# A change to a kernel

A Trainium2 kernel in raw Bass. Each change is traced through the code before it is run; then its result is given, and at the end why.

## The inputs

From the reference program:

~~~python
kernel_name = 'mk_gnn_resnorm_d4_gnn_r32_96f92c'
~~~

The reference program's inputs, by name, type and shape:

~~~text
x: float32 [50000, 128]
src: int32 [25000]
dst: int32 [25000]
edge_attr_128: float32 [25000, 128]
L0_gnn_W: float32 [128, 128]
L0_gnn_b: float32 [128]
L0_gnn_gamma: float32 [128]
L0_gnn_beta: float32 [128]
L1_gnn_weight: float32 [128, 128]
L1_gnn_bias: float32 [128]
L2_gnn_Wq: float32 [128, 128]
L2_gnn_bq: float32 [128]
L2_gnn_Wk: float32 [128, 128]
L2_gnn_bk: float32 [128]
L2_gnn_Wv: float32 [128, 128]
L2_gnn_bv: float32 [128]
L2_gnn_Wo: float32 [128, 128]
L2_gnn_bo: float32 [128]
L2_gnn_Wc: float32 [128, 8]
L2_gnn_bc: float32 [8]
L2_gnn_W1: float32 [128, 512]
L2_gnn_b1: float32 [512]
L2_gnn_W2: float32 [512, 128]
L2_gnn_b2: float32 [128]
L2_gnn_g1: float32 [128]
L2_gnn_be1: float32 [128]
L2_gnn_g2: float32 [128]
L2_gnn_be2: float32 [128]
L3_gnn_W: float32 [128, 128]
L3_gnn_b: float32 [128]
L3_gnn_alpha: float32 []
L3_gnn_gamma: float32 [128]
L3_gnn_beta: float32 [128]
~~~

## The kernel

This version passes the check below. Parts that the changes do not touch are left out, as marked.

~~~python
from contextlib import ExitStack
import concourse.bass as bass
from concourse import mybir
F32 = mybir.dt.float32
BF16 = mybir.dt.bfloat16
FP16 = mybir.dt.float16
I32 = mybir.dt.int32
ALU = mybir.AluOpType
ACT = mybir.ActivationFunctionType
AX = mybir.AxisListType
P = 128
D = 128
N = 50000
# ... lines 14 to 16 left out
T = 200
EP = T * P
SC = 4
RE = P - 2
ET = T * RE
TB = 100
GT = 4
EG = T // GT
NJ = 8
# ... lines 26 to 29 left out
EPS = 1e-5
BIG = 1.0e30
FAR = 1 << 20
def after(n, k=1):
    return n * k + k
class Ctx:
    def __init__(self, nc, stack):
        self.nc, self.stack = nc, stack
        self.sems = []
        self.dram = {}
    def sb(self, stack, name, shape, dt=F32):
        return stack.enter_context(self.nc.sbuf_tensor(name, shape, dt))
    def ps(self, stack, name, shape, dt=F32):
        return stack.enter_context(self.nc.psum_tensor(name, shape, dt))
    def sem(self, stack, name):
        return stack.enter_context(self.nc.semaphore(name))
def clear_semaphores(nc, sems):
    with nc.Block() as block:
        @block.gpsimd
        def _(pool):
            for s in sems:
                pool.sem_clear(s)
# ... lines 52 to 54 left out
def ids_phase(k):
    nc = k.nc
    with ExitStack() as st:
        rows = k.sb(st, "ids_rows_i", [TB, 2, 2, P], I32)
# ... lines 59 to 118 left out
        k.done = [padded, loaded, step, turned, stored]
        clear_semaphores(nc, k.done)
def constants_phase(k):
    nc = k.nc
    with ExitStack() as st:
# ... lines 124 to 157 left out
        clear_semaphores(nc, [made, step])
def count_phase(k):
    nc = k.nc
    with ExitStack() as st:
# ... lines 162 to 178 left out
        with nc.Block() as block:
            @block.sync
            def _(sp):
                for table in (k.agg, k.x3):
# ... lines 183 to 185 left out
            def _(dve):
# ... lines 187 to 200 left out
                for g in range(EG):
# ... lines 202 to 243 left out
        clear_semaphores(nc, [low_made, hot, used, step, based, rooted, filled])
def paced(eng, k, sem, value):
    eng.wait_ge(sem, value)
    eng.sem_inc(k.paces, 1)
LS = 5
US = 3
def rank_and_sum_phase(k, order, rows):
    nc = k.nc
    with ExitStack() as st:
# ... lines 253 to 261 left out
        eid = k.sb(st, "rank_eid", [P, T], I32)
# ... lines 263 to 274 left out
        in0, out0 = list(k.gather_base), list(k.scatter_base)
        for g in range(EG):
            k.gather_base[g % SC] += 16 * GT
        for g in range(EG):
            k.scatter_base[g % US] += 16 * GT
        def landed(g):
            return in0[g % SC] + g // SC * 16 * GT + 16 * GT
        def stored(g):
            return out0[g % US] + g // US * 16 * GT + 16 * GT
        with nc.Block() as block:
            @block.sync
            def _(sp):
# ... lines 287 to 297 left out
                pipeline(EG, (load_src, 0), (load_dst, 0))
            @block.gpsimd
            def _(pool):
                nc.gpsimd.iota(eid[:, :], pattern=[[P, T]], base=0, channel_multiplier=1).then_inc(s["numbered"], 1)
                def gather(g):
                    if g >= SC:
                        pool.wait_ge(k.gathered[g % SC], landed(g - SC))
                    for t in range(g * GT, (g + 1) * GT):
                        nc.gpsimd.indirect_dma_start(
                            out=rows[:, t, :], out_offset=None, in_=k.x,
                            in_offset=bass.IndirectOffsetOnAxis(ap=k.node_idx[:, 0, t:t + 1], axis=0))\
                            .then_inc(k.gathered[g % SC], 16)
                def scatter(g):
                    pool.wait_ge(s["copied"], (g + 1) * GT)
                    for j in range(GT):
                        t = g * GT + j
                        nc.gpsimd.indirect_dma_start(
                            out=k.agg, out_offset=bass.IndirectOffsetOnAxis(ap=order.last_idx[:, t:t + 1], axis=0),
                            in_=sums[:, g % US, j, :], in_offset=None, bounds_check=N - 1, oob_is_err=False)\
                            .then_inc(k.scattered[g % US], 16)
                pipeline(EG, (gather, 0), (scatter, 3))
                for g in range(EG - US, EG):
                    pool.wait_ge(k.scattered[g % US], stored(g))
            @block.vector
            def _(dve):
                dve.wait_ge(s["numbered"], 1)
                nc.vector.memset(load4[:, :, 3], 0)
                nc.vector.tensor_copy(load4[:, :, 2], eid[:, :])
# ... lines 326 to 362 left out
                def masks(n):
# ... lines 364 to 374 left out
                pipeline(T, (hots, 0), (twins, 0), (ranks, 3), (picks, 2), (masks, 2))
                dve.wait_ge(s["ranked"], T)
            @block.scalar
            def _(act):
# ... lines 379 to 390 left out
                def copy_sums(n):
                    g = n // GT
                    if g >= US:
                        act.wait_ge(k.scattered[g % US], stored(g - US))
# ... lines 395 to 397 left out
                def weigh(n):
                    g = n // GT
                    if n % GT == 0:
                        act.wait_ge(k.gathered[g % SC], landed(g))
# ... lines 402 to 407 left out
            def _(pe):
# ... lines 409 to 429 left out
                def sum_up(n):
# ... lines 431 to 444 left out
                pipeline(T, (add, 0), (look_up, 0), (lambda n: n + 1 < T and turn(n + 1), 0), (sum_up, LS))
        clear_semaphores(nc, list(s.values()))
def order_phase(k, order, tag):
    nc = k.nc
    sorted_ = order.payload is not None
    with ExitStack() as st:
        row4 = k.sb(st, tag + "_row4", [TB, 2, P, 4], I32)
# ... lines 452 to 458 left out
        with nc.Block() as block:
# ... lines 460 to 474 left out
            def _(dve):
                at = 0
                if sorted_:
# ... lines 478 to 486 left out
                    nc.vector.tensor_copy(order.eid[:, :], cols[:, 2, :]).then_inc(s["step"], 1)
# ... lines 488 to 505 left out
            def _(pe):
# ... lines 507 to 513 left out
                else:
                    pe.sem_inc(s["turned"], 1)
                pe.wait_ge(s["shifted"], 16)
                for b in range(2):
                    last = nc.tensor.transpose(pt[:, 3, b * TB:(b + 1) * TB], nxt[:, b, :], k.ident[0:TB, 0:TB])
                last.then_inc(s["turned"], 1)
# ... lines 520 to 527 stand in the diff
        row_b = k.sb(st, tag + "_row_b", [P, 2, GT, P])
        same = k.sb(st, tag + "_same", [P, 2, GT, P])
        cross = k.sb(st, tag + "_cross", [P, 2, GT, P])
        vals = k.sb(st, tag + "_vals", [P, 2, GT, D]) if weigh else None
        sums = k.sb(st, tag + "_sums", [P, SS, GT, D])
        acc = [k.ps(st, f"{tag}_acc{j}", [P, 512]) for j in range(GT)]
        if project is not None:
            turned_sb = k.sb(st, tag + "_turned_sb", [P, 2, GT, P])
            sent = k.sb(st, tag + "_sent", [P, SS, GT, D])
            pt = [k.ps(st, f"{tag}_pt{u}", [P, GT, P]) for u in range(2)]
            pp = [k.ps(st, f"{tag}_pp{u}", [P, GT, D]) for u in range(2)]
        else:
            sent = sums
        names = ["row_ready0", "row_ready1", "masks", "weighed", "summed", "copied", "turned", "turned_copied",
                 "projected", "project_copied", "rows_in0", "rows_in1", "rows_in2"]
        s = {x: k.sem(st, f"{tag}_{x}") for x in names}
        got, put = k.gathered, k.scattered
        in0, out0 = list(k.gather_base), list(k.scatter_base)
        if linear:
            got = [s[f"rows_in{u}"] for u in range(SS)]
        for u in range(SS):
            if not linear:
                k.gather_base[u] += (EG + SS - 1 - u) // SS * 16 * GT
            k.scatter_base[u] += (EG + SS - 1 - u) // SS * 16 * GT
        sems = list(s.values())
# ... lines 553 to 556 left out
        def stored(g):
            return out0[g % SS] + (g // SS + 1) * 16 * GT
        def also(engine):
            return {"sync": beside.sync_stages, "vector": beside.vector_stages, "scalar": beside.scalar_stages,
                    "tensor": beside.tensor_stages}[engine] if beside else ()
        with nc.Block() as block:
            @block.sync
            def _(sp):
                def load(g):
                    if g >= 2:
                        sp.wait_ge(s["masks"], g - 1)
                    sp.dma_start(row_b[:, g % 2, :, :].rearrange("p t e -> p (t e)"),
# ... lines 569 to 580 stand in the diff
                    beside.close_sync(sp)
            @block.gpsimd
            def _(pool):
                def gather(g):
# ... lines 585 to 588 left out
                    for j in range(GT):
                        t = g * GT + j
                        nc.gpsimd.indirect_dma_start(
                            out=rows[:, g % SS, j, :], out_offset=None, in_=table,
                            in_offset=bass.IndirectOffsetOnAxis(ap=index[:, t:t + 1], axis=0))\
                            .then_inc(got[g % SS], 16)
                def scatter(g):
# ... lines 596 to 599 left out
                    for j in range(GT):
                        t = g * GT + j
                        nc.gpsimd.indirect_dma_start(
# ... lines 603 to 608 stand in the diff
                    pipeline(EG, (gather, 0), (scatter, 2 if project is None else 3))
                for g in range(EG - SS, EG):
                    pool.wait_ge(put[g % SS], stored(g))
            @block.vector
            def _(dve):
                def masks(g):
# ... lines 615 to 621 left out
                    nc.vector.tensor_tensor(cross[:, u, :, :], row_b[:, u, :, :], prev,
                                            ALU.is_equal).then_inc(s["masks"], 1)
                def weighed(g):
                    dve.wait_ge(got[g % SS], landed(g))
                    weigh(dve, vals[:, g % 2, :, :], rows[:, g % SS, :, :], g).then_inc(s["weighed"], 1)
                if beside:
                    beside.open_vector(dve)
# ... lines 629 to 635 stand in the diff
                    if project is not None and g >= SS:
                        act.wait_ge(s["turned"], g - SS + 1)
                    elif g >= SS:
# ... lines 639 to 648 left out
                def copy_projected(g):
                    act.wait_ge(s["projected"], g + 1)
                    if g >= SS:
                        act.wait_ge(put[g % SS], stored(g - SS))
                    nc.scalar.activation(sent[:, g % SS, :, :], pp[g % 2][:, :, :], ACT.Copy)\
                        .then_inc(s["project_copied"], 1)
# ... lines 655 to 661 stand in the diff
            def _(pe):
                def sum_up(g):
                    u = g % 2
                    pe.wait_ge(s["masks"], g + 1)
# ... lines 666 to 695 left out
                        mm = nc.tensor.matmul(pp[g % 2][:, j, :], turned_sb[:, g % 2, j, :], project, start=False,
                                              stop=j == GT - 1, skip_group_check=True)
                    mm.then_inc(s["projected"], 1)
# ... lines 699 to 708 stand in the diff
        self.payload, self.eid = payload, eid
class Chain:
    def __init__(self, eng, sem, steps):
        self.eng, self.sem, self.steps = eng, sem, steps
# ... lines 713 to 738 left out
def node_rows(table, n, p, width=D):
    at = slice(n * P * NJ, n * P * NJ + p * NJ) if isinstance(n, int) else bass.ds(n * (P * NJ), P * NJ)
# ... lines 741 to 743 left out
class Linear:
    def __init__(self, k, st, tag, weight, bias=None, cols=NJ, out=None, spare=None):
        self.k, self.weight, self.bias, self.cols = k, weight, bias, cols
        banks = cols // 4
        self.turned_ps = spare or [k.ps(st, f"{tag}_tps{b}", [P, 4, P]) for b in range(banks)]
        self.out = out or [k.ps(st, f"{tag}_out{b}", [P, 4, D]) for b in range(banks)]
        self.turned_sb = k.sb(st, f"{tag}_tsb", [P, cols, P])
        self.turned = k.sem(st, tag + "_turned")
        self.copied = k.sem(st, tag + "_copied")
        self.made = k.sem(st, tag + "_made")
        self.free = k.sem(st, tag + "_free")
        self.sems = [self.turned, self.copied, self.made, self.free]
# ... lines 756 to 761 left out
    def copy(self, act, n, p):
# ... lines 763 to 781 left out
class Norm:
    STEPS = 4
    def __init__(self, k, st, tag, cols=NJ, eps=EPS, factor=1.0, slots=2, floor=None):
        self.k, self.cols, self.eps, self.factor, self.floor = k, cols, eps, factor, floor
        self.stats = k.sb(st, tag + "_stats", [P, slots, cols, 6])
        self.mean, self.gap, self.var, self.root, self.scale, self.shift = (
            k.sb(st, f"{tag}_{x}", [P, slots, cols]) for x in ("mean", "gap", "var", "root", "scale", "shift"))
        self.bias = k.sb(st, tag + "_bias", [P, 1])
        self.seen = k.sem(st, tag + "_seen")
        self.rooted = k.sem(st, tag + "_rooted")
        self.scaled = k.sem(st, tag + "_scaled")
        self.shifted = k.sem(st, tag + "_shifted")
        self.steps = k.sem(st, tag + "_steps")
        self.set = k.sem(st, tag + "_set")
        self.sems = [self.seen, self.rooted, self.scaled, self.shifted, self.steps, self.set]
# ... lines 797 to 799 left out
    def statistics(self, dve, n, u, p, rows):
        v, c, s = self.k.nc.vector, self.chain, self.stats
        mean, gap, var = self.mean[0:p, u, :], self.gap[0:p, u, :], self.var[0:p, u, :]
# ... lines 803 to 808 left out
        c.link(v.tensor_tensor(mean, s[0:p, u, :, 1], s[0:p, u, :, 4], ALU.add))
        c.link(v.tensor_tensor(gap, gap, gap, ALU.mult))
        v.tensor_scalar(mean, mean, 0.5, None, ALU.mult)
# ... lines 812 to 816 left out
        dve.sem_inc(self.seen, 1)
# ... lines 818 to 829 left out
    def normalise(self, dve, n, u, p, out, rows):
        self.invert(dve, n, u, p)
        for j in range(self.cols):
            ins = self.k.nc.vector.tensor_scalar(out[0:p, j, :], rows[0:p, j, :], self.mean[0:p, u, j:j + 1],
                                                 self.scale[0:p, u, j:j + 1], ALU.subtract, ALU.mult)
        return ins
    def negate(self, dve, n, u, p):
        self.invert(dve, n, u, p)
        self.k.nc.vector.scalar_tensor_tensor(self.shift[0:p, u, :], self.mean[0:p, u, :], -1.0,
# ... lines 839 to 845 left out
YS = 4
def moments_phase(k):
    nc = k.nc
    with ExitStack() as st:
        x = k.sb(st, "mom_x", [P, YS, NJ, D])
        agg = k.sb(st, "mom_agg", [P, YS, NJ, D])
# ... lines 852 to 855 left out
        mean = k.sb(st, "mom_mean", [P, 1])
# ... lines 857 to 866 left out
        s = {t: k.sem(st, "mom_" + t) for t in ["wloaded", "summed", "step", "pstep", "astep", "begun", "owned", "made",
                                               "used"] + [f"{c}_in{u}" for c in ("x", "agg") for u in range(YS)]
# ... lines 869 to 871 left out
        with nc.Block() as block:
            @block.sync
            def _(sp):
                def load(n):
# ... lines 876 to 881 left out
                    sp.dma_start(agg[0:p, u, :, :], node_rows(k.agg, n, p)).then_inc(s[f"agg_in{u}"], 16)
# ... lines 883 to 886 left out
                load(0)
# ... lines 888 to 890 left out
                pipeline(NG + 1, (lambda n: n and load(n), 0), (store, YS - 1))
# ... lines 892 to 894 left out
            def _(dve):
                nc.vector.memset(y[:, :, :, D:D + 1], 1.0).then_inc(s["begun"], 1)
                def make(n):
# ... lines 898 to 900 left out
                    for j in range(NJ):
                        ins = nc.vector.scalar_tensor_tensor(
                            y[0:p, u, j, 0:D], agg[0:p, u, j, :], k.dinv[0:p, n * NJ + j:n * NJ + j + 1],
# ... lines 904 to 911 left out
                c.link(nc.vector.tensor_copy(mean[:, :], cov[:, D:D + 1]))
                c.link(nc.vector.tensor_scalar(mean_b[:, :], k.ones[:, :], mean[:, 0:1], None, ALU.mult))
# ... lines 914 to 947 left out
            def _(pe):
# ... lines 949 to 960 left out
                pe.sem_inc(s["summed"], 1)
                pe.wait_ge(s["step"], 3)
                nc.tensor.transpose(tps[0:1, 0:P], mean[:, 0:1], k.ident[:, :]).then_inc(s["pstep"], 1)
# ... lines 964 to 971 left out
        clear_semaphores(nc, list(s.values()))
def load_constants(k, names):
    nc = k.nc
    with ExitStack() as st:
# ... lines 976 to 982 left out
        clear_semaphores(nc, [got])
def split_biases(k, st, tag, biases, parts=None):
# ... lines 985 to 988 left out
    with ExitStack() as inner:
# ... lines 990 to 1014 left out
        clear_semaphores(nc, [step])
    return parts
CS = 4
def send_payloads(k, pool):
    def sent(g):
        return k.scatter_base[RF + g % 2] + g // 2 * 16 * GT + 16 * GT
    for g in range(EG):
        if g >= 2:
            pool.wait_ge(k.scattered[RF + g % 2], sent(g - 2))
        for t in range(g * GT, (g + 1) * GT):
            k.nc.gpsimd.indirect_dma_start(
                out=k.sorted4[:, :], out_offset=bass.IndirectOffsetOnAxis(ap=k.rank[:, t:t + 1], axis=0),
                in_=k.payload[:, t, :], in_offset=None).then_inc(k.scattered[RF + g % 2], 16)
    for g in range(EG - 2, EG):
        pool.wait_ge(k.scattered[RF + g % 2], sent(g))
def capsules_phase(k):
    nc = k.nc
    with ExitStack() as st:
        w1 = k.sb(st, "cap_w1", [P, D])
        b1 = k.sb(st, "cap_b1", [3, D])
        load_constants(k, [(w1[:, :], k.a["L1_gnn_weight"]), (b1[:, :], k.a["L1_gnn_bias"].partition_broadcast(3))])
# ... lines 1036 to 1049 left out
        with nc.Block() as block:
            @block.sync
            def _(sp):
                def load(n):
# ... lines 1054 to 1070 left out
                pipeline(NG + 1, (store_cap, 9), (store_x1, 5), (load, 0))
# ... lines 1072 to 1118 left out
            def _(act):
                def copy(what, tps, out):
# ... lines 1121 to 1155 left out
                pipeline(NG + 1, (copy("conv", conv_tps, conv_t), 0),
                         (lambda n: norm.square_root(act, n, n % CS, tail(n)), 1), (copy("caps", caps_tps, caps_t), 2),
# ... lines 1158 to 1195 left out
        clear_semaphores(nc, norm.sems + list(s.values()))
class Wide:
    def __init__(self, k, st):
        self.id_col = k.sb(st, "w_id", [P, T])
        self.own, self.far, self.last = (k.sb(st, "w_" + x, [P, T], I32) for x in ("own", "far", "last"))
def wide_order_phase(k, wide):
    nc = k.nc
    with ExitStack() as st:
        row4 = k.sb(st, "wo_row4", [TB, 2, RE, 4], I32)
        next4 = k.sb(st, "wo_next4", [TB, 2, RE, 4], I32)
# ... lines 1206 to 1241 left out
                v.tensor_copy(row3[:, :, 2, 0:RE], next4[:, :, :, 0]).then_inc(s["rows"], 1)
# ... lines 1243 to 1293 left out
        clear_semaphores(nc, list(s.values()))
RT = 2 * GT
RU = T // RT
RF = 3
def pipeline(units, *stages):
    for m in range(units + max(lag for _, lag in stages)):
        for stage, lag in stages:
            if 0 <= m - lag < units:
                stage(m - lag)
def routing_phase(k, wide, steps):
    nc = k.nc
    with ExitStack() as st:
        def sb(name, shape, dt=F32):
            return k.sb(st, "ro_" + name, shape, dt)
# ... lines 1308 to 1321 left out
        names = (["blank", "rows0", "rows1", "paired", "product", "weighed", "valued", "mask_made", "mask_kept0",
# ... lines 1323 to 1325 left out
                  "inverse", "scored", "sent"]
                 + [f"{x}_in{u}" for x in ("mask", "far", "both") for u in range(RF)])
        s = {x: k.sem(st, "ro_" + x) for x in names}
        sems = list(s.values())
        in0, out0 = list(k.gather_base), list(k.scatter_base)
        for u in range(2):
            s[f"got{u}"] = k.gathered[u]
            k.gather_base[u] += (RU + 1 - u) // 2 * 32 * RT
        for u in range(RF):
            s[f"put{u}"] = k.scattered[u]
            k.scatter_base[u] += (RU + RF - 1 - u) // RF * 16 * RT
        own, sent = y, far
# ... lines 1338 to 1348 left out
        def end_pieces(n):
            cuts = sorted({tile(n, 0), min(max(tile(n, 0), TB), tile(n, RT)), tile(n, RT)})
            return list(zip(cuts, cuts[1:]))
# ... lines 1352 to 1354 left out
        with nc.Block() as block:
            @block.sync
            def _(sp):
# ... lines 1358 to 1373 left out
                def keep(n):
                    u = n % RF
                    sp.wait_ge(s["mask_made"], n + 1)
                    sp.dma_start(k.masks[n], flat(mask[:, u, :, :])).then_inc(s[f"mask_kept{u}"], 16)
# ... lines 1378 to 1384 left out
                def load(step):
                    def load_masks(n):
# ... lines 1387 to 1389 left out
                        sp.dma_start(flat(mask[:, u, :, :]), k.masks[n]).then_inc(s[f"mask_in{u}"], 16)
# ... lines 1391 to 1405 left out
                for step in range(1, steps + 1):
                    masks, pairs = load(step)
                    if step > 1:
                        for n in range(RF):
                            masks(n)
                    hand(step - 1)
                    if step == 1:
                        for n in range(RF):
                            masks(n)
                    if step < steps:
                        pairs(0)
                        pipeline(RU, (lambda n: masks(n + RF) if n + RF < RU else None, 0),
# ... lines 1418 to 1421 left out
            def _(pool):
                def gather(n):
# ... lines 1424 to 1429 left out
                    for j in range(RT):
                        t = tile(n, j)
                        for rows, column in ((far[real, u, j, :], wide.far), (own[real, n % 2, j, :], wide.own)):
                            nc.gpsimd.indirect_dma_start(
                                out=rows, out_offset=None, in_=k.layer1_halves,
                                in_offset=bass.IndirectOffsetOnAxis(ap=column[real, t:t + 1], axis=0))\
# ... lines 1436 to 1449 left out
                def scatter(n):
                    u = n % RF
                    pool.wait_ge(s["sent"], n + 1)
# ... lines 1453 to 1459 left out
                for u in range(RF):
                    pool.wait_ge(s[f"put{u}"], k.scatter_base[u])
            @block.vector
            def _(dve):
# ... lines 1464 to 1526 left out
                def send(n):
                    g, u, w = (steps - 1) * RU + n, n % RF, n % 2
                    dve.wait_ge(s["inverse"], g + 1)
                    if n >= RF:
                        dve.wait_ge(s[f"put{u}"], out0[u] + n // RF * 16 * RT)
                    v.tensor_tensor(by_head(sent[real, u, :, :]), by_head(y[real, w, :, :]),
                                    per_head(inv[real, w, :], RE), ALU.mult).then_inc(s["sent"], 1)
                pipeline(RU, (measure(steps), 0), (send, 1))
            @block.scalar
            def _(act):
# ... lines 1537 to 1556 left out
                def squares(step):
                    def stage(n):
                        g, w = (step - 1) * RU + n, n % 2
                        act.wait_ge(s["summed"], g + 1)
                        if step == steps and n >= 2:
                            act.wait_ge(s["sent"], n - 1)
# ... lines 1563 to 1569 left out
                def inverse(step):
                    def stage(n):
# ... lines 1572 to 1579 left out
                        if step == steps and n >= 2:
                            act.wait_ge(s["sent"], n - 1)
# ... lines 1582 to 1639 left out
        clear_semaphores(nc, sems)
# ... lines 1641 to 1644 left out
def attention_weights_phase(k, stack):
# ... lines 1646 to 1650 left out
    with ExitStack() as st:
# ... lines 1652 to 1682 left out
        clear_semaphores(nc, list(s.values()))
        split_biases(k, st, "aw_bias", [b[:, 0, :], b[:, 1, :], b[:, 2, :], bc[:, :], bo[:, :]],
                     k.qkv_parts + [k.bc_parts, k.bo_parts])
def scores_phase(k, o):
    nc = k.nc
    C = 2 * GT
    with ExitStack() as st:
        rows = k.sb(st, "sc_rows", [P, SC, C, 2 * D])
# ... lines 1691 to 1706 left out
        in0 = list(k.gather_base)
        for u in range(SC):
            k.gather_base[u] += (EG + SC - 1 - u) // SC * 32 * GT
        full = E // (GT * P)
        assert full % 2 == 0 and full + 2 == EG
        def run(*stages):
            pipeline(EG, *((lambda g, f=f: f(g, g // 2, g % 2, P), lag) for f, lag in stages))
        with nc.Block() as block:
            @block.sync
            def _(sp):
                edge_attr = k.a["edge_attr_128"]
                def load(g, i, u, p):
                    sp.wait_ge(s["attr_free"], g + 1)
                    if not isinstance(g, int) or g < full:
                        at = slice(g * (GT * P), (g + 1) * (GT * P)) if isinstance(g, int) else bass.ds(g * (GT * P), GT * P)
# ... lines 1722 to 1730 left out
                    else:
                        sp.sem_inc(s[f"attr{u}"], 16)
                def put(g, i, u, p):
                    sp.wait_ge(s["value"], g + 2)
                    at = slice(g * (GT * P), (g + 1) * (GT * P)) if isinstance(g, int) else bass.ds(g * (GT * P), GT * P)
# ... lines 1736 to 1738 left out
                for u in range(2):
                    sp.sem_inc(s[f"value_put{u}"], 16)
                run((load, 0), (put, 3))
                for u in range(2):
                    sp.wait_ge(s[f"value_put{u}"], 16 * (EG // 2) + 16)
            @block.gpsimd
            def _(pool):
                for g in range(EG):
                    if g >= SC:
                        pool.wait_ge(s["added"], g - SC + 1)
                    for c in range(2):
                        for j in range(GT):
                            t = g * GT + j
                            nc.gpsimd.indirect_dma_start(
                                out=rows[:, g % SC, c * GT + j, :], out_offset=None, in_=k.layer1,
                                in_offset=bass.IndirectOffsetOnAxis(ap=k.node_idx[:, c, t:t + 1], axis=0))\
                                .then_inc(k.gathered[g % SC], 16)
            @block.vector
            def _(dve):
# ... lines 1758 to 1760 left out
                dve.sem_inc(s["scored"], 1)
                def add(g, i, u, p):
                    q = g % SC
                    dve.wait_ge(k.gathered[q], in0[q] + (g // SC + 1) * 32 * GT)
# ... lines 1765 to 1770 left out
                def score(g, i, u, p):
# ... lines 1772 to 1778 left out
                    nc.vector.tensor_tensor(k.scores[:, slice(g * GT, g * GT + GT) if isinstance(g, int) else bass.ds(g * GT, GT), :],
# ... lines 1780 to 1784 left out
            def _(act):
                def copy(g, i, u, p):
# ... lines 1787 to 1797 left out
                act.sem_inc(s["copied"], 1)
                act.sem_inc(s["value"], 1)
                run((values, 2), (copy, 1), (lambda g, i, u, p: norm.square_root(act, g, u, p), 0))
            @block.tensor
            def _(pe):
                pe.sem_inc(s["made"], 1)
                pe.sem_inc(s["attr_free"], 2)
                def turn(g, i, u, p):
# ... lines 1806 to 1814 left out
                    pe.sem_inc(s["attr_free"], 1)
# ... lines 1816 to 1833 left out
        clear_semaphores(nc, norm.sems + list(s.values()))
def softmax_phase(k, o):
    nc = k.nc
    with ExitStack() as st:
        def sb(name, shape, dt=F32):
            return k.sb(st, "sm_" + name, shape, dt)
# ... lines 1840 to 1859 left out
        with nc.Block() as block:
# ... lines 1861 to 1877 left out
            def _(dve):
# ... lines 1879 to 1965 left out
                dve.sem_inc(s["unpacked"], 1)
# ... lines 1967 to 1997 left out
        clear_semaphores(nc, list(s.values()))
class SecondInput:
    def __init__(self, k, st):
        self.k = k
        def sb(name, shape):
            return k.sb(st, "si_" + name, shape)
        self.b2 = sb("b2", [P, D])
        self.both = sb("both", [P, 2, NJ, 2 * D])
        self.xin, self.x2, self.rest = (sb(x, [P, 2, NJ, D]) for x in ("xin", "x2", "rest"))
        load_constants(k, [(self.b2[:, :], k.a["L2_gnn_b2"].partition_broadcast(P))])
        self.norm = Norm(k, st, "si_norm")
        names = ["ready0", "ready1", "added", "x2_made", "rest_made", "x2_put0", "x2_put1", "rest_put0", "rest_put1"]
        self.s = {x: k.sem(st, "si_" + x) for x in names}
        self.sems = list(self.s.values()) + self.norm.sems
        self.sync_stages = (self.load, 0), (self.store, 4)
        self.vector_stages = (self.negate, 2), (self.add, 1), (self.double, 3)
        self.scalar_stages = (self.root, 1), (self.normalise, 2)
        self.tensor_stages = ()
    def load(self, n):
        s, sp, u = self.s, self.k.nc.sync, n % 2
# ... lines 2018 to 2024 left out
        s, sp, u = self.s, self.k.nc.sync, n % 2
# ... lines 2026 to 2072 left out
            act.wait_ge(s[f"x2_put{u}"], n // 2 * 16)
        self.norm.normalise_on_act(act, n, u, p, self.x2[:, u, :, :], self.xin[:, u, :, :]).then_inc(s["x2_made"], 1)
    def open_tensor(self, pe):
# ... lines 2076 to 2082 stand in the diff
    with ExitStack() as st:
        def sb(name, shape):
            return k.sb(st, "tf_" + name, shape)
# ... lines 2086 to 2088 left out
        x2, msum, rest = (sb(x, [P, TL, NJ, D]) for x in ("x2", "msum", "rest"))
        xm, xn, x3in, x3 = (sb(x, [P, 2, NJ, D]) for x in ("xm", "xn", "x3in", "x3"))
        x_t = sb("x_t", [P, 2, NJ, P])
# ... lines 2092 to 2098 stand in the diff
        h_ps = [k.ps(st, f"tf_h_ps{b}", [P, 4 * P]) for b in range(NB)]
        o_ps = [k.ps(st, f"tf_o_ps{b}", [P, 4, D]) for b in range(2)]
        names = (["xm_made", "rest_made", "normed", "turned", "x_copied", "hidden_made", "bent", "out_made", "x3_added",
# ... lines 2102 to 2104 left out
        load_constants(k, [(w1[:, :], a["L2_gnn_W1"]),
                           (w2[:, :, :], a["L2_gnn_W2"].rearrange("(b p) d -> p b d", p=P)),
                           (g2[:, :], a["L2_gnn_g2"].rearrange("(p r) -> p r", r=1)),
                           (be2[:, :], a["L2_gnn_be2"].rearrange("(p r) -> p r", r=1))]
# ... lines 2109 to 2115 stand in the diff
            return in0[g % XS] + g // XS * 16 * GT + 16 * GT
        def sent(g):
            return out0[g % RF] + g // RF * 16 * GT + 16 * GT
        def nth(n):
            return n // TL * 16 + 16
        with nc.Block() as block:
            @block.sync
            def _(sp):
                def load(n):
# ... lines 2125 to 2132 left out
                def store(n):
                    sp.wait_ge(s["x3_made"], n + 1)
                    sp.dma_start(node_rows(k.x3, n, tail(n)), x3[0:tail(n), n % 2, :, :]).then_inc(s[f"stored{n % 2}"], 16)
                def landed(n):
                    sp.wait_ge(s[f"stored{n % 2}"], n // 2 * 16 + 16)
                    sp.sem_inc(s["landed"], 1)
                sp.dma_start(last_id[:, :], by_src.id_row[0:EP].rearrange("(r g e) -> r g e", r=1, e=GT * P)[:, :, GT * P - 1],
                             allow_slow_non_contiguous=True).then_inc(s["last_in"], 16)
                pipeline(NG + 1, (load, 0), (store, 4), (landed, 5))
            @block.gpsimd
            def _(pool):
                pool.wait_ge(s["indexed"], 1)
                def fetch(g):
                    if g >= XS:
                        pool.wait_ge(k.scattered[(g - XS) % RF], sent(g - XS))
                    blocks = pool.value_load(unit[0:1, 1, g:g + 1], min_val=1, max_val=NG + 1)
                    paced(pool, k, s["landed"], blocks)
                    for j in range(GT):
                        t = g * GT + j
                        nc.gpsimd.indirect_dma_start(
                            out=edge_x[:, g % XS, j, :], out_offset=None, in_=k.x3,
                            in_offset=bass.IndirectOffsetOnAxis(ap=src_idx[:, t:t + 1], axis=0))\
                            .then_inc(k.gathered[g % XS], 16)
                def send(g):
                    pool.wait_ge(k.gathered[g % XS], fetched(g))
                    for j in range(GT):
                        t = g * GT + j
# ... lines 2160 to 2167 stand in the diff
                v = nc.vector
                for norm in norms:
                    norm.prepare(dve)
                v.tensor_scalar(src_idx[:, :], by_src.id_col[:, :], float(N - 1), None, ALU.min)
# ... lines 2172 to 2210 left out
            def _(act):
# ... lines 2212 to 2228 left out
                def finish(n):
# ... lines 2230 to 2232 left out
                    norms[1].normalise_on_act(act, n, u, p, x3[:, u, :, :], x3in[:, u, :, :]).then_inc(s["x3_made"], 1)
# ... lines 2234 to 2237 left out
            def _(pe):
# ... lines 2239 to 2261 left out
                def put_out(n):
# ... lines 2263 to 2265 left out
                    for h in range(2):
                        pe.wait_ge(s["bent"], n * (2 * NB) + (h + 1) * NB)
                        for j in range(4):
                            for b in range(NB):
                                mm = nc.tensor.matmul(o_ps[h][0:p, j, :], hidden[:, h, b, j * P:j * P + p], w2[:, b, :],
                                                      start=b == 0, stop=b == NB - 1)
# ... lines 2272 to 2277 stand in the diff
        self.k = k
        def sb(name, shape):
            return k.sb(st, "op_" + name, shape)
        self.w, self.w_t, self.bias, self.beta = sb("w", [P, D]), sb("w_t", [P, D]), sb("bias", [P, D]), sb("beta", [P, D])
        self.gamma, self.mix, self.floor = sb("gamma", [P, D]), sb("mix", [P, 4]), sb("floor", [P, NCOL])
        self.x3, self.part, self.own, self.shifted = (sb(x, [P, 2, NJ, D]) for x in ("x3", "part", "own", "shifted"))
        load_constants(k, [(self.w[:, :], a["L3_gnn_W"]), (self.bias[:, :], a["L3_gnn_b"].partition_broadcast(P)),
                           (self.gamma[:, :], a["L3_gnn_gamma"].partition_broadcast(P)),
                           (self.beta[:, :], a["L3_gnn_beta"].partition_broadcast(P)),
                           (self.mix[:, 0:1], a["L3_gnn_alpha"].partition_broadcast(P))])
        mix, bias, w_t, floor = self.mix, self.bias, self.w_t, self.floor
        with ExitStack() as inner:
            w_ps = k.ps(inner, "op_w_ps", [P, 512])
            s = {x: k.sem(inner, "op_" + x) for x in ("w_turned", "w_step", "w_exp")}
            with nc.Block() as block:
                @block.vector
                def _(dve):
                    v = nc.vector
                    c = Chain(dve, s["w_step"], 7)
                    c.begin(0)
                    c.link(v.tensor_tensor(floor[:, :], k.degree[:, :], k.degree[:, :], ALU.mult))
                    c.link(v.tensor_scalar(floor[:, :], floor[:, :], EPS, None, ALU.mult))
                    dve.wait_ge(s["w_exp"], 1)
                    c.link(v.tensor_scalar(mix[:, 1:2], mix[:, 1:2], 1.0, None, ALU.add))
                    c.link(v.reciprocal(mix[:, 2:3], mix[:, 1:2]))
                    c.link(v.tensor_scalar(mix[:, 3:4], mix[:, 2:3], -1.0, 1.0, ALU.mult, ALU.add))
                    c.link(v.tensor_scalar(bias[:, :], bias[:, :], mix[:, 2:3], None, ALU.mult))
                    dve.wait_ge(s["w_turned"], 1)
                    c.link(v.tensor_scalar(w_t[:, :], w_ps[:, 0:D], mix[:, 2:3], None, ALU.mult))
                    c.end()
                @block.scalar
                def _(act):
                    nc.scalar.activation(mix[:, 1:2], mix[:, 0:1], ACT.Exp, scale=-1.0).then_inc(s["w_exp"], 1)
                @block.tensor
                def _(pe):
                    nc.tensor.transpose(w_ps[:, 0:D], self.w[:, :], k.ident[:, :]).then_inc(s["w_turned"], 1)
            clear_semaphores(nc, list(s.values()))
    def begin(self, st):
# ... lines 2316 to 2320 left out
        self.sems = list(self.s.values()) + self.conv.sems
        self.sync_stages = (self.load, 0), (self.store, 3)
        self.vector_stages = (self.mix_in, 1), (self.finish, 2)
        self.scalar_stages = (self.copy, 1),
        self.tensor_stages = (self.turn, 1), (self.product, 1)
    def load(self, n):
        s, sp, u = self.s, self.k.nc.sync, n % 2
# ... lines 2328 to 2333 left out
        sp.dma_start(self.x3[0:tail(n), u, :, :], node_rows(self.k.x3, n, tail(n))).then_inc(s[f"ready{u}"], 16)
    def store(self, n):
        s, sp, u = self.s, self.k.nc.sync, n % 2
# ... lines 2337 to 2347 left out
    def open_vector(self, dve):
        dve.sem_inc(self.conv.free, 1)
    def mix_in(self, n):
# ... lines 2351 to 2358 left out
        dve.scalar_tensor_tensor(self.part[0:p, u, :, :], self.x3[0:p, u, :, :], self.mix[0:p, 3:4], wide(self.bias),
# ... lines 2360 to 2362 left out
        dve.tensor_tensor(self.shifted[0:p, u, :, :], self.x3[0:p, u, :, :], wide(self.beta),
# ... lines 2364 to 2367 left out
    def finish(self, n):
# ... lines 2369 to 2380 left out
        dve.sem_inc(self.conv.free, 1)
    def open_scalar(self, act):
        act.sem_inc(self.conv.copied, 1)
    def copy(self, n):
        if n <= NG:
            self.conv.copy(self.k.nc.scalar, n, tail(n))
    def open_tensor(self, pe):
        pe.sem_inc(self.conv.made, 1)
    def turn(self, n):
        pe, u = self.k.nc.tensor, n % 2
        if n <= NG:
            pe.wait_ge(self.s[f"ready{u}"], n // 2 * 16 + 16)
            self.conv.turn(pe, n, tail(n), self.x3[:, u, :, :])
# ... lines 2394 to 2396 left out
ML = 3
def mean_layer_phase(k, own_part, out):
    nc = k.nc
    with ExitStack() as st:
        def sb(name, shape):
            return k.sb(st, "ml_" + name, shape)
        agg, own, shifted = (sb(x, [P, ML, NJ, D]) for x in ("agg", "own", "shifted"))
        z, scaled, total, res = (sb(x, [P, 2, NJ, D]) for x in ("z", "scaled", "total", "res"))
        norms = [Norm(k, st, "ml_norm0", floor=own_part.floor), Norm(k, st, "ml_norm1")]
        conv = Linear(k, st, "ml_conv", own_part.w_t[:, :])
        names = (["z_made", "normed", "gained", "added", "res_made", "stored0", "stored1"]
                 + [f"{x}_in{u}" for x in ("agg", "own", "shifted") for u in range(ML)])
# ... lines 2409 to 2411 left out
        with nc.Block() as block:
            @block.sync
            def _(sp):
                def load(tile, table, what, free):
# ... lines 2416 to 2424 left out
                pipeline(NG + 1, (load(agg, k.agg, "agg", conv.turned), 0), (load(own, k.own, "own", s["z_made"]), 0),
                         (load(shifted, k.shifted, "shifted", s["added"]), 2), (store, 5))
# ... lines 2427 to 2429 left out
            def _(pool):
                def gain(n):
                    u, p = n % 2, tail(n)
                    pool.wait_ge(s["normed"], n + 1)
                    nc.gpsimd.tensor_tensor(scaled[0:p, u, :, :], scaled[0:p, u, :, :],
                                            own_part.gamma[0:p, :].unsqueeze(1).broadcast_to([p, NJ, D]),
# ... lines 2436 to 2438 left out
            def _(dve):
# ... lines 2440 to 2442 left out
                dve.sem_inc(conv.free, 1)
                def gather_up(n):
# ... lines 2445 to 2454 left out
                    dve.sem_inc(conv.free, 1)
# ... lines 2456 to 2470 left out
            def _(act):
                act.sem_inc(conv.copied, 1)
# ... lines 2473 to 2484 left out
                pipeline(NG + 1, (lambda n: conv.copy(act, n, tail(n)), 0), (normalise, 2), (finish, 4), (root(0), 1),
                         (root(1), 3))
            @block.tensor
            def _(pe):
                pe.sem_inc(conv.made, 1)
                def turn(n):
                    pe.wait_ge(s[f"agg_in{n % ML}"], nth(n))
                    conv.turn(pe, n, tail(n), agg[:, n % ML, :, :])
                pipeline(NG + 1, (turn, 0), (lambda n: conv.product(pe, n, tail(n)), 0))
        clear_semaphores(nc, [x for norm in norms for x in norm.sems] + conv.sems + list(s.values()))
ROUTING_STEPS = 4
def build(nc, a, out):
# ... lines 2497 to 2499 left out
    with ExitStack() as st:
        k.paces = k.sem(st, "paces")
        k.gather_base, k.scatter_base = [0] * SC, [0] * (RF + 2)
        k.gathered = [k.sem(st, f"gathered{u}") for u in range(SC)]
        k.scattered = [k.sem(st, f"scattered{u}") for u in range(RF + 2)]
        k.src_row = nc.dram_tensor("src_row", (EP + 1,), F32, kind="Internal").ap()
        k.dst_row = nc.dram_tensor("dst_row", (EP + 1,), F32, kind="Internal").ap()
        k.sorted4 = nc.dram_tensor("sorted4", (EP, 4), I32, kind="Internal").ap()
        k.sorted_row = nc.dram_tensor("sorted_row", (EP + 1,), F32, kind="Internal").ap()
        k.agg = nc.dram_tensor("agg", (N, D), F32, kind="Internal").ap()
        k.layer1 = nc.dram_tensor("layer1", (N, 2 * D), F32, kind="Internal").ap()
        k.layer1_halves = k.layer1.rearrange("n (c d) -> (n c) d", c=2)
        k.masks = nc.dram_tensor("masks", (RU, P, RT * RE), F32, kind="Internal").ap()
        k.far = nc.dram_tensor("far", (RU, P, RT * D), F32, kind="Internal").ap()
        k.both = nc.dram_tensor("both", (RU, P, RT * D), F32, kind="Internal").ap()
        k.values = nc.dram_tensor("values", (EP, D + NH), F32, kind="Internal").ap()
        k.msum = nc.dram_tensor("msum", (N, D), F32, kind="Internal").ap()
        k.edge_rows = nc.dram_tensor("edge_rows", (EP, D), F32, kind="Internal").ap()
        k.y = nc.dram_tensor("y", (N, D), F32, kind="Internal").ap()
        k.x3 = nc.dram_tensor("x3", (N, D), F32, kind="Internal").ap()
        k.own = nc.dram_tensor("own", (N, D), F32, kind="Internal").ap()
        k.shifted = nc.dram_tensor("shifted", (N, D), F32, kind="Internal").ap()
# ... lines 2522 to 2539 left out
        k.before = k.sb(st, "before", [P, P])
# ... lines 2541 to 2543 left out
        k.node_idx = k.sb(st, "node_idx", [P, 2, T], I32)
# ... lines 2545 to 2551 left out
        k.rank = k.sb(st, "rank", [P, T], I32)
        k.payload = k.sb(st, "payload", [P, T, 4], I32)
        by_dst = Order(k.dst_row, k.id_col[:, 0, 1, :], k.sb(st, "d_prev", [P, T]), k.sb(st, "d_last", [P, T], I32))
        by_src = Order(k.sorted_row, k.sb(st, "s_id", [P, T]), k.sb(st, "s_prev", [P, T]),
                       k.sb(st, "s_last", [P, T], I32), k.sorted4, k.sb(st, "s_eid", [P, T], I32))
        constants_phase(k)
        ids_phase(k)
        with ExitStack() as filling:
            x_src = k.sb(filling, "x_src", [P, T, D])
            order_phase(k, by_dst, "ord_d")
            count_phase(k)
            rank_and_sum_phase(k, by_dst, x_src)
        moments_phase(k)
        capsules_phase(k)
        order_phase(k, by_src, "ord_s")
# ... lines 2567 to 2575 left out
        scores_phase(k, by_dst)
        softmax_phase(k, by_dst)
        def by_head(dve, out, rows, g):
            return nc.vector.tensor_tensor(
                out.rearrange("p t (h d) -> p t h d", h=NH), rows[:, :, 0:D].rearrange("p t (h d) -> p t h d", h=NH),
                rows[:, :, D:D + NH].unsqueeze(3).broadcast_to([P, GT, NH, HD]), ALU.mult)
        with ExitStack() as second:
# ... lines 2583 to 2593 stand in the diff
    "L3_gnn_" + x for x in "W b alpha gamma beta".split()]
def kernel(**inputs):
    import numpy as _np
# ... lines 2597 to 2609 left out
~~~

## The check

Each version is built for the chip and then run in the instruction-level simulator with its race detector on. The run must end, and the outputs must be finite and agree with the reference within bounds. A version can fail by a data race, a semaphore race, a deadlock, NaN or inf, wrong values, a read of memory that it has not written, or a refusal by the build. The simulator fills memory that was never written with NaN and refuses most reads of bytes that still belong to an earlier tile.

## Change 1, to the kernel above

~~~diff
--- before.py
+++ after.py
@@ -520,8 +520,9 @@
         clear_semaphores(nc, list(s.values()))
 SS = 3
 def segment_sum_phase(k, order, table, width, index, dest, tag, weigh, project=None, bias=None,
-                      beside=None):
+                      beside=None, late=None):
     linear = index is None
+    ahead = AHEAD if late else 0
     nc = k.nc
     with ExitStack() as st:
         rows = k.sb(st, tag + "_rows", [P, SS, GT, width])
@@ -569,12 +570,14 @@
                                  order.id_row[g * (GT * P):(g + 1) * (GT * P)].partition_broadcast(P))\
                       .then_inc(s[f"row_ready{g % 2}"], 16)
                 def load_rows(g):
+                    if g == 0 and late:
+                        sp.wait_ge(late.done, 1)
                     if g >= SS:
                         sp.wait_ge(s["summed"], (g - SS + 1) * GT)
                     sp.dma_start(rows[:, g % SS, :, :], table[g * (GT * P):(g + 1) * (GT * P), :]
                                  .rearrange("(t p) d -> p t d", p=P)).then_inc(got[g % SS], 16)
                 if linear:
-                    pipeline(EG, (load, 0), (load_rows, 0), *also("sync"))
+                    pipeline(EG, (load, ahead), (load_rows, ahead), *also("sync"))
                 else:
                     pipeline(EG, (load, 0), *also("sync"))
                 if beside:
@@ -603,6 +606,8 @@
                             out=dest, out_offset=bass.IndirectOffsetOnAxis(ap=order.last_idx[:, t:t + 1], axis=0),
                             in_=sent[:, g % SS, j, :], in_offset=None, bounds_check=N - 1, oob_is_err=False)\
                             .then_inc(put[g % SS], 16)
+                if late:
+                    late.issue(pool)
                 if linear:
                     pipeline(EG, (scatter, 0))
                 else:
@@ -629,7 +634,7 @@
                 if weigh:
                     pipeline(EG, (masks, 0), (weighed, 0), *also("vector"))
                 else:
-                    pipeline(EG, (masks, 0), *also("vector"))
+                    pipeline(EG, (masks, ahead), *also("vector"))
             @block.scalar
             def _(act):
                 def copy(g):
@@ -655,7 +660,7 @@
                 if beside:
                     beside.open_scalar(act)
                 if project is None:
-                    pipeline(EG, (copy, 0), *also("scalar"))
+                    pipeline(EG, (copy, ahead), *also("scalar"))
                 else:
                     pipeline(EG, (copy_turned, 1), (copy_projected, 2), (copy, 0), *also("scalar"))
             @block.tensor
@@ -699,10 +704,10 @@
                 if beside:
                     beside.open_tensor(pe)
                 if project is None:
-                    pipeline(EG, (sum_up, 0), *also("tensor"))
+                    pipeline(EG, (sum_up, ahead), *also("tensor"))
                 else:
                     pipeline(EG, (turn, 1), (product, 2), (sum_up, 0), *also("tensor"))
-        clear_semaphores(nc, sems + (beside.sems if beside else []))
+        clear_semaphores(nc, sems + (beside.sems if beside else []) + ([late.done] if late else []))
 class Order:
     def __init__(self, id_row, id_col, prev_col, last_idx, payload=None, eid=None):
         self.id_row, self.id_col, self.prev_col, self.last_idx = id_row, id_col, prev_col, last_idx
@@ -2076,7 +2081,9 @@
         pass
 TL = 3
 XS = 4
-def transformer_phase(k, by_src):
+LATE = 8
+AHEAD = 8
+def transformer_phase(k, by_src, src_idx):
     nc = k.nc
     a = k.a
     NB = 4
@@ -2092,7 +2099,6 @@
         edge_x = sb("edge_x", [P, XS, GT, D])
         last_id = sb("last_id", [1, EG])
         unit = k.sb(st, "tf_unit", [1, 2, EG], I32)
-        src_idx = k.sb(st, "tf_src_idx", [P, T], I32)
         hidden = sb("hidden", [P, 2, NB, 4 * P])
         norms = [Norm(k, st, f"tf_norm{m}") for m in range(2)]
         x_ps = [k.ps(st, f"tf_x_ps{b}", [P, 4, P]) for b in range(2)]
@@ -2109,7 +2115,7 @@
                        + [(b1[:, b:b + 1], a["L2_gnn_b1"][b * P:(b + 1) * P].rearrange("(p r) -> p r", r=1))
                           for b in range(NB)])
         in0, out0 = list(k.gather_base), list(k.scatter_base)
-        for g in range(EG):
+        for g in range(EG - LATE):
             k.gather_base[g % XS] += 16 * GT
             k.scatter_base[g % RF] += 16 * GT
         def fetched(g):
@@ -2160,8 +2166,8 @@
                         nc.gpsimd.indirect_dma_start(
                             out=k.edge_rows, out_offset=bass.IndirectOffsetOnAxis(ap=by_src.eid[:, t:t + 1], axis=0),
                             in_=edge_x[:, g % XS, j, :], in_offset=None).then_inc(k.scattered[g % RF], 16)
-                pipeline(EG, (fetch, 0), (send, 2))
-                for g in range(EG - RF, EG):
+                pipeline(EG - LATE, (fetch, 0), (send, 2))
+                for g in range(EG - LATE - RF, EG - LATE):
                     pool.wait_ge(k.scattered[g % RF], sent(g))
             @block.vector
             def _(dve):
@@ -2272,6 +2278,39 @@
                         mm.then_inc(s["out_made"], 1)
                 pipeline(NG + 1, (hide, 2), (turn, 1), (put_out, 2))
         clear_semaphores(nc, [x for norm in norms for x in norm.sems] + list(s.values()))
+class LateRows:
+    def __init__(self, k, st, by_src, src_idx):
+        self.k, self.by_src, self.src_idx = k, by_src, src_idx
+        self.rows = k.sb(st, "late_rows", [P, LATE, GT, D])
+        self.done = k.sem(st, "late_done")
+    def issue(self, pool):
+        k = self.k
+        in0, out0 = list(k.gather_base), list(k.scatter_base)
+        for i in range(LATE):
+            k.gather_base[i % XS] += 16 * GT
+            k.scatter_base[RF + i % 2] += 16 * GT
+        def sent(i):
+            return out0[RF + i % 2] + i // 2 * 16 * GT + 16 * GT
+        def fetch(i):
+            for j in range(GT):
+                t = (EG - LATE + i) * GT + j
+                k.nc.gpsimd.indirect_dma_start(
+                    out=self.rows[:, i, j, :], out_offset=None, in_=k.x3,
+                    in_offset=bass.IndirectOffsetOnAxis(ap=self.src_idx[:, t:t + 1], axis=0))\
+                    .then_inc(k.gathered[i % XS], 16)
+        def send(i):
+            pool.wait_ge(k.gathered[i % XS], in0[i % XS] + i // XS * 16 * GT + 16 * GT)
+            if i >= 2:
+                pool.wait_ge(k.scattered[RF + i % 2], sent(i - 2))
+            for j in range(GT):
+                t = (EG - LATE + i) * GT + j
+                k.nc.gpsimd.indirect_dma_start(
+                    out=k.edge_rows, out_offset=bass.IndirectOffsetOnAxis(ap=self.by_src.eid[:, t:t + 1], axis=0),
+                    in_=self.rows[:, i, j, :], in_offset=None).then_inc(k.scattered[RF + i % 2], 16)
+        pipeline(LATE, (fetch, 0), (send, 2))
+        for i in range(LATE - 2, LATE):
+            pool.wait_ge(k.scattered[RF + i % 2], sent(i))
+        pool.sem_inc(self.done, 1)
 class OwnPart:
     def __init__(self, k, st):
         nc, a = k.nc, k.a
@@ -2583,11 +2622,14 @@
             second_input = SecondInput(k, second)
             segment_sum_phase(k, by_src, k.values, D + NH, by_src.eid, k.msum, "msg", by_head, k.wo[:, :],
                               k.bo_parts, second_input)
-        transformer_phase(k, by_src)
+        src_idx = k.sb(st, "src_idx", [P, T], I32)
+        transformer_phase(k, by_src, src_idx)
         own_part = OwnPart(k, st)
         with ExitStack() as meaning:
             own_part.begin(meaning)
-            segment_sum_phase(k, by_dst, k.edge_rows, D, None, k.agg, "mean", None, beside=own_part)
+            late = LateRows(k, meaning, by_src, src_idx)
+            segment_sum_phase(k, by_dst, k.edge_rows, D, None, k.agg, "mean", None, beside=own_part,
+                              late=late)
         mean_layer_phase(k, own_part, out)
 _INS = ["x", "src", "dst", "edge_attr_128"] + ["L0_gnn_W", "L0_gnn_b", "L0_gnn_gamma", "L0_gnn_beta", "L1_gnn_weight",
     "L1_gnn_bias"] + ["L2_gnn_" + x for x in ("Wq bq Wk bk Wv bv Wo bo Wc bc W1 b1 W2 b2 g1 be1 g2 be2").split()] + [
~~~

### Trace

1. Hunks in order.
 - `segment_sum_phase` gains `late`, and `ahead = 8` when it is given.
 - The sync engine's `load_rows(0)` waits on `late.done`. `load` and `load_rows` take lag `ahead`.
 - The pool runs `late.issue(pool)` before the scatters.
 - `masks`, `copy` and `sum_up` take lag `ahead`, and the closing clear adds `late.done`.
 - `transformer_phase` takes `src_idx` from outside. Its edge loop, bases and final waits cover `EG - LATE` = 42 groups.
 - `LateRows` is new: SBUF `late_rows` [128, 8, 4, 128], semaphore `late_done`, gathers on `k.gathered[0..3]` and scatters on `k.scattered[RF], k.scattered[RF+1]`, which are indices 3 and 4.
 - `build` allocates `src_idx` and `late`, and passes them on.

2. Constants: T = 200, GT = 4, so EG = 50. RF = 3, XS = SC = 4. One group of four indirect DMAs adds 16 * GT = 64 to its semaphore. `late_rows` costs 8 * 4 * 128 * 4 = 16384 bytes per partition; `src_idx` is 800 bytes, now kept longer. The total cannot be formed because allocations are left out. Among the printed buffers of this phase are `rows` 6 KiB, `row_b`, `same`, `cross` 4 KiB each, `sums` 6 KiB and four own-part tiles of 8 KiB each, far from the limit by themselves. No PSUM tile is added.

3. Does the lag of 8 lock the engines? On every engine except the pool, slot m runs the segment stage for m - 8 and then the beside stages at their old lags. At slots 0 to 7 the sync engine runs `own_part.load(0..7)` and stores up to 4. At slot 8 it runs `load(0)` and stops in `load_rows(0)` at `sp.wait_ge(late.done, 1)`. In `late.issue` the pool waits only on gather and scatter semaphores, which its own DMAs raise, so it reaches `pool.sem_inc(self.done, 1)` without the sync engine. In a middle slot, m = 30, segment group 22 is loaded, masked, summed and copied in the same relative order as before. At the last slot, m = 57, group 49 runs; the beside stages ended earlier. The loop line is `range(units + max(...))`, which extends every engine except the pool to 58 slots. No cycle appears.

4. Are the transformer counts right after the cut? Groups 0 to 41 give 11, 11, 10, 10 gather groups on the four slots, and 14 scatter groups on each of three slots. The base loop uses the same `range(EG - LATE)`. The final waits cover g = 39, 40, 41, one per scatter slot, with `sent(39)` = out0[0] + 13 * 64 + 64, the full count. `fetched` and `sent` are unchanged and agree with the bases.

5. Who writes `src_idx` and `k.x3` before the late gathers? `v.tensor_scalar(src_idx[:, :], by_src.id_col[:, :], float(N - 1), None, ALU.min)` writes the whole [128, 200] tile in the transformer block, now under the outer handle. `k.x3` is complete because `landed(n)` waits for every stored block on the sync engine before that block ends. Late group i uses t = (42 + i) * 4 + j, from 168 to 199, inside the tile. These reads close.

6. The late gathers: `in0` is read after the transformer's bump. `send(0)` waits `in0[0] + 64`; `fetch(4)`, the next user of slot 0, is issued at slot 4 of the pipeline, after that wait at slot 2. `send(4)` waits `in0[0] + 128`. The last, `send(7)`, waits `in0[3] + 128`. No two unfinished groups share a gather semaphore at a wait, and each of the eight groups has its own part of `late_rows`. This is exact.

7. The late scatters: what is the real value of `k.scattered[3]` and `k.scattered[4]` when `out0 = list(k.scatter_base)` is taken? Their earlier user is `send_payloads`. It runs `for g in range(EG)` with `.then_inc(k.scattered[RF + g % 2], 16)`, so each of the two semaphores gets 25 groups of 64, which is 1600. Its `sent(g)` is `k.scatter_base[RF + g % 2] + g // 2 * 16 * GT + 16 * GT`. The whole function is printed and never adds to `k.scatter_base`.

8. Does another line raise base entries 3 and 4? `rank_and_sum_phase` raises `g % US`, entries 0 to 2. `segment_sum_phase` raises `u in range(SS)`, 0 to 2. `routing_phase` raises `range(RF)`, 0 to 2. The transformer raises `g % RF`, 0 to 2. The start is `[0] * (RF + 2)`. Part of `capsules_phase`, including the call, is left out, so a bump there cannot be excluded outright; none is printed, and the helper reads the base live instead of taking a copy and raising it. None of the printed clears names `k.scattered`. On the printed lines `out0[3]` = `out0[4]` = 0 while the semaphores stand at 1600.

9. Follow the values. `sent(i)` is 0 + i // 2 * 64 + 64: `send(2)` and `send(3)` wait for 64, `send(4)` and `send(5)` for 128, `send(6)` and `send(7)` for 192, and the two final waits, i = 6 and 7, for 256. A semaphore at 1600 meets every one at once. The new scatters raise the count from 1600 to 1856 on each semaphore, and no wait asks for a value above 1600.

10. The consequence: `pool.sem_inc(self.done, 1)` runs after the last scatters are issued, not after they land. The sync engine then passes `sp.wait_ge(late.done, 1)` and issues `sp.dma_start(rows[:, g % SS, :, :], table[...])` with `table` = `k.edge_rows`. The late scatters write `k.edge_rows` at the rows in `by_src.eid[:, t:t + 1]`, which may be any of the table. The Trainium skill's DMA page says nothing orders DMAs across the 16 engines, and that a DMA reading what an earlier one wrote must wait for the full completion count. That count is never awaited, so the DRAM write and DRAM read are unordered.

11. Could that be caught first as a semaphore fault? The stale waits are met by old increments in a fixed way: 1600 was reached and waited for (`sent(48)` and `sent(49)` equal 24 * 64 + 64 = 1600) phases earlier. No new increment competes to meet them, so the defect shows in memory. Early reads could also leave unwritten or wrong rows, but the unordered pair is present on every schedule.

12. Remaining places: `late.done` is raised once, awaited once and cleared after the block, so it is consistent. The scatters of `segment_sum_phase` go to `k.agg` on slots 0 to 2 with their own raised bases. Both indirect DMAs use the pool queue with DRAM and SBUF operands, the same form as the transformer's.

13. Weighing: the lags, counts, gather waits and moved tile close. The scatter waits of `LateRows` start from a base that omits 1600 earlier increments, so the ready signal does not cover the scatters. The forecast is a data race on `k.edge_rows` between the late scatters and the segment phase's row loads. The remaining chance of a pass rests on a base bump in the omitted part of `capsules_phase`.

Verdict before the run: it fails with a data race (chance of passing: 12 in 100).

### Result

The version produced NaN or inf.

~~~text
NonfiniteError: edge_rows has 1024 nan elements, 1.5625%
~~~

## Trying a fix

Steps 7 to 10 found this fault. The 1024 NaN elements in `edge_rows` are eight rows of 128, 1.5625% of one 512-row load, likely late scatters not yet landed. `send_payloads` must add its 1600 per semaphore to `k.scatter_base`, so that `out0` in `LateRows` is true.

~~~diff
--- before.py
+++ after.py
@@ -1033,4 +1033,6 @@
     for g in range(EG - 2, EG):
         pool.wait_ge(k.scattered[RF + g % 2], sent(g))
+    for g in range(EG):
+        k.scatter_base[RF + g % 2] += 16 * GT
 def capsules_phase(k):
     nc = k.nc
~~~

The base rises only after the last call of the helper's own `sent`, so its waits keep their values. `LateRows` then starts from 1600 and ends by waiting for 1856 on each semaphore, which covers all its scatters before `late.done` rises. The risk is a left-out user of entries 3 and 4, or a left-out raise, which would make a wait unreachable. No space is added, and the lags of 8 keep the old relative order. A pass is likely. Chance of passing: 87 in 100.

The patched version passed the check.

The run confirms that counting the 1600 earlier increments in the base makes the waits of `LateRows` sufficient; the patched version was not run on a chip. The patch cures the fault, adds no wait and keeps the whole change. What it gives up is the early `done`, which was never sound. That the eight rows were late scatters stays likely, as the try says. No other printed place needs the same mend.

## Why change 1 failed

A wait for at least a count covers new DMAs only if its target starts from every increment already on the semaphore. `k.scattered` is in no printed clear, so the base that a later user starts from has to include what `send_payloads` added, and it did not. The call of `send_payloads` stands on a left-out line; that it runs before `LateRows` rests on that line, and the failure and the passing patch fit it.

Before the change no printed code used entries 3 and 4 after `send_payloads`. The transformer sent all 50 groups on `k.scattered[g % RF]`, whose bases were raised.

A chip could be harmed: the Trainium skill's DMA page orders a dependent DMA only by the full completion count, so stale rows could be summed. Not run.

The trace in hindsight. Steps 7 to 10 found the stale base and the early `done`. Step 13 went wrong in the kind of failure: "The forecast is a data race on `k.edge_rows`", and the verdict took it over. Step 11 had named the other outcome, "Early reads could also leave unwritten or wrong rows", but the forecast assumed that the missing order would be reported as a race before the data was examined.

The printed code says what the reader would meet. `k.edge_rows` is an Internal DRAM tensor, and the rows at `by_src.eid` for t = 168 to 199 get their first write from the late scatters. A row read too early is thus unwritten, and the check's own text says that such memory holds NaN.

Step 8 left room for a raise in the omitted part of `capsules_phase`. The pass of the patched version speaks against one, since a second raise would have put the waits of `LateRows` out of reach.

To carry over. When a change reuses a semaphore that is never cleared, compare the base its new waits start from with every earlier increment, including a user that was formerly the last one. If the data behind a premature wait has never been written, the symptom can be the simulator's NaN fill instead of a reported race.
